# First version of a hand-synchronised four-layer conditional residual kernel with hi/lo float32r matmuls and rolled expert loops

A Trainium2 kernel in raw Bass, reviewed for correctness before it was run.

## The reference

~~~python
import numpy as np
import jax
import jax.numpy as jnp
def _softmax(x, axis=-1):
    return jax.nn.softmax(x, axis=axis)
def _gelu(x):
    return jax.nn.gelu(x, approximate=True)
def _silu(x):
    return jax.nn.silu(x)
def _sigmoid(x):
    return jax.nn.sigmoid(x)
def _layernorm(x, axis=-1, eps=1e-05):
    m = jnp.mean(x, axis=axis, keepdims=True)
    v = jnp.var(x, axis=axis, keepdims=True)
    return (x - m) / jnp.sqrt(v + eps)
def _scatter_add(tgt, idx, src, axis=0):
    return tgt.at[idx].add(src)
def _segment_sum(src, seg, n):
    return jax.ops.segment_sum(src, seg, n)
kernel_name = 'mk_cond_resid_d4_seqx_r4_8db887'
def setup_inputs(seed: int=0):
    np.random.seed(seed)
    _w = jnp.asarray
    def _rec_inputs():
        import jax
        import jax.numpy as jnp
        _rk = jax.random.key(seed)
        x = 7.22e-05 + 1 * jax.random.normal(jax.random.fold_in(_rk, 1), (4, 512, 256), jnp.float32)
        _lenS = 512 - jax.random.randint(jax.random.fold_in(_rk, 7), (4,), 0, max(1, 512 // 4) + 1, jnp.int32)
        _lenS2 = 512 - jax.random.randint(jax.random.fold_in(_rk, 8), (4,), 0, max(1, 512 // 4) + 1, jnp.int32)
        cond_8 = jax.random.uniform(jax.random.fold_in(_rk, 11), (4, 8), jnp.float32, 0.0, 0.999837)
        return (x, cond_8)
    x, cond_8 = _rec_inputs()
    def _L0_cond_setup():
        import jax, jax.numpy as jnp
        import numpy as np
        key = jax.random.key(seed)
        k1, k2, k3, k4, k5 = jax.random.split(key, 5)
        B, N, T, O, G = (32, 64, 256, 256, 8)
        x = jax.random.normal(k1, (B, N, T), dtype=jnp.float32)
        y = jax.random.uniform(k2, (B, G), dtype=jnp.float32)
        weight = jax.random.normal(k3, (G, O, T), dtype=jnp.float32) * (1.0 / np.sqrt(T))
        mask = jax.random.uniform(k4, (O, T), dtype=jnp.float32)
        bias = jax.random.normal(k5, (O,), dtype=jnp.float32)
        return {'x': x, 'y': y, 'weight': weight, 'mask': mask, 'bias': bias}
    _L0_cond_all = _L0_cond_setup()
    _L0_cond_in = {k: v for k, v in _L0_cond_all.items() if k in ('weight', 'mask', 'bias')}
    del _L0_cond_all
    def _L1_cond_setup():
        import jax, jax.numpy as jnp
        import numpy as np
        B, S, D = (16, 512, 256)
        E, H = (8, 512)
        key = jax.random.key(seed)
        ks = jax.random.split(key, 8)
        scale = 0.02
        x = jax.random.normal(ks[0], (B, S, D), dtype=jnp.float32)
        opcode_onehot = jax.random.uniform(ks[1], (B, E), dtype=jnp.float32)
        W_up = jax.random.normal(ks[2], (E, H, D), dtype=jnp.float32) * scale
        b_up = jnp.zeros((E, H), dtype=jnp.float32)
        W_gate = jax.random.normal(ks[3], (E, H, D), dtype=jnp.float32) * scale
        b_gate = jnp.zeros((E, H), dtype=jnp.float32)
        W_down = jax.random.normal(ks[4], (E, D, H), dtype=jnp.float32) * scale
        b_down = jnp.zeros((E, D), dtype=jnp.float32)
        return {'x': x, 'opcode_onehot': opcode_onehot, 'W_up': W_up, 'b_up': b_up, 'W_gate': W_gate, 'b_gate': b_gate, 'W_down': W_down, 'b_down': b_down}
    _L1_cond_all = _L1_cond_setup()
    _L1_cond_in = {k: v for k, v in _L1_cond_all.items() if k in ('W_up', 'b_up', 'W_gate', 'b_gate', 'W_down', 'b_down')}
    del _L1_cond_all
    def _L2_cond_setup():
        import jax, jax.numpy as jnp
        import numpy as np
        TOP_K = 2
        NUM_MOE_LAYERS = 12
        def _gemma_mlp(x, gate_w, up_w, down_w):
            g = jnp.einsum('bsh,hi->bsi', x, gate_w)
            u = jnp.einsum('bsh,hi->bsi', x, up_w)
            return jnp.einsum('bsi,ih->bsh', jax.nn.gelu(g, approximate=True) * u, down_w)
        key = jax.random.key(seed)
        ks = jax.random.split(key, 8)
        B, S, H, I, E = (32, 64, 256, 1024, 8)
        std = 0.02
        return {'x': jax.random.normal(ks[0], (B, S, H), jnp.float32), 'router_logits': jax.random.normal(ks[1], (B, E), jnp.float32), 'skill_gate': jax.random.normal(ks[2], (E, H, I), jnp.float32) * std, 'skill_up': jax.random.normal(ks[3], (E, H, I), jnp.float32) * std, 'skill_down': jax.random.normal(ks[4], (E, I, H), jnp.float32) * std, 'shared_gate': jax.random.normal(ks[5], (H, I), jnp.float32) * std, 'shared_up': jax.random.normal(ks[6], (H, I), jnp.float32) * std, 'shared_down': jax.random.normal(ks[7], (I, H), jnp.float32) * std}
    _L2_cond_all = _L2_cond_setup()
    _L2_cond_in = {k: v for k, v in _L2_cond_all.items() if k in ('skill_gate', 'skill_up', 'skill_down', 'shared_gate', 'shared_up', 'shared_down')}
    del _L2_cond_all
    def _L3_cond_setup():
        import jax, jax.numpy as jnp
        import numpy as np
        R = 16
        ALPHA = 32.0
        SCALING = ALPHA / R
        key = jax.random.key(seed)
        ks = jax.random.split(key, 6)
        B, T, C, O, E = (16, 375, 256, 256, 8)
        x = jax.random.normal(ks[0], (B, T, C), dtype=jnp.float32)
        w = jax.random.uniform(ks[1], (B, E), dtype=jnp.float32)
        W_base = jax.random.normal(ks[2], (O, C), dtype=jnp.float32) * 0.02
        b_base = jax.random.normal(ks[3], (O,), dtype=jnp.float32) * 0.02
        As = jax.random.normal(ks[4], (E, R, C), dtype=jnp.float32) * 0.02
        Bs = jax.random.normal(ks[5], (E, O, R), dtype=jnp.float32) * 0.02
        return {'x': x, 'w': w, 'W_base': W_base, 'b_base': b_base, 'As': As, 'Bs': Bs}
    _L3_cond_all = _L3_cond_setup()
    _L3_cond_in = {k: v for k, v in _L3_cond_all.items() if k in ('W_base', 'b_base', 'As', 'Bs')}
    del _L3_cond_all
    return {'x': x, 'cond_8': cond_8, 'L0_cond_weight': _L0_cond_in['weight'], 'L0_cond_mask': _L0_cond_in['mask'], 'L0_cond_bias': _L0_cond_in['bias'], 'L1_cond_W_up': _L1_cond_in['W_up'], 'L1_cond_b_up': _L1_cond_in['b_up'], 'L1_cond_W_gate': _L1_cond_in['W_gate'], 'L1_cond_b_gate': _L1_cond_in['b_gate'], 'L1_cond_W_down': _L1_cond_in['W_down'], 'L1_cond_b_down': _L1_cond_in['b_down'], 'L2_cond_skill_gate': _L2_cond_in['skill_gate'], 'L2_cond_skill_up': _L2_cond_in['skill_up'], 'L2_cond_skill_down': _L2_cond_in['skill_down'], 'L2_cond_shared_gate': _L2_cond_in['shared_gate'], 'L2_cond_shared_up': _L2_cond_in['shared_up'], 'L2_cond_shared_down': _L2_cond_in['shared_down'], 'L3_cond_W_base': _L3_cond_in['W_base'], 'L3_cond_b_base': _L3_cond_in['b_base'], 'L3_cond_As': _L3_cond_in['As'], 'L3_cond_Bs': _L3_cond_in['Bs']}
def reference(x, cond_8, L0_cond_weight, L0_cond_mask, L0_cond_bias, L1_cond_W_up, L1_cond_b_up, L1_cond_W_gate, L1_cond_b_gate, L1_cond_W_down, L1_cond_b_down, L2_cond_skill_gate, L2_cond_skill_up, L2_cond_skill_down, L2_cond_shared_gate, L2_cond_shared_up, L2_cond_shared_down, L3_cond_W_base, L3_cond_b_base, L3_cond_As, L3_cond_Bs):
    import jax
    import jax.numpy as jnp
    def _L0_cond_ref(x, y, weight, mask, bias):
        import jax, jax.numpy as jnp
        import numpy as np
        masked_w = weight * mask[None, :, :]
        w_bot = jnp.einsum('bg,got->bot', y, masked_w)
        return jnp.einsum('bnt,bot->bno', x, w_bot) + bias
    def _L1_cond_ref(x, opcode_onehot, W_up, b_up, W_gate, b_gate, W_down, b_down):
        import jax, jax.numpy as jnp
        import numpy as np
        B, S, D = (16, 512, 256)
        E, H = (8, 512)
        expert = jnp.argmax(opcode_onehot, axis=-1)
        wu, bu = (W_up[expert], b_up[expert])
        wg, bg = (W_gate[expert], b_gate[expert])
        wd, bd = (W_down[expert], b_down[expert])
        up = jnp.einsum('bsd,bhd->bsh', x, wu) + bu[:, None, :]
        gate = jnp.einsum('bsd,bhd->bsh', x, wg) + bg[:, None, :]
        hidden = jax.nn.silu(up) * gate
        out = jnp.einsum('bsh,bdh->bsd', hidden, wd) + bd[:, None, :]
        return out
    def _L2_cond_ref(x, router_logits, skill_gate, skill_up, skill_down, shared_gate, shared_up, shared_down):
        import jax, jax.numpy as jnp
        import numpy as np
        TOP_K = 2
        NUM_MOE_LAYERS = 12
        def _gemma_mlp(x, gate_w, up_w, down_w):
            g = jnp.einsum('bsh,hi->bsi', x, gate_w)
            u = jnp.einsum('bsh,hi->bsi', x, up_w)
            return jnp.einsum('bsi,ih->bsh', jax.nn.gelu(g, approximate=True) * u, down_w)
        B = x.shape[0]
        E = skill_gate.shape[0]
        rw = jax.nn.softmax(router_logits.astype(jnp.float32), axis=-1)
        w, sel = jax.lax.top_k(rw, TOP_K)
        w = w / w.sum(axis=-1, keepdims=True)
        w = w.astype(x.dtype)
        scale = 1.0 / NUM_MOE_LAYERS
        w = scale * w + (1.0 - scale) * jax.lax.stop_gradient(w)
        dense_w = jnp.zeros((B, E), x.dtype).at[jnp.arange(B)[:, None], sel].add(w)
        def step(acc, params):
            g, u, d, we = params
            return (acc + we[:, None, None] * _gemma_mlp(x, g, u, d), None)
        out, _ = jax.lax.scan(step, jnp.zeros_like(x), (skill_gate, skill_up, skill_down, dense_w.T))
        out = out + _gemma_mlp(x, shared_gate, shared_up, shared_down)
        return out
    def _L3_cond_ref(x, w, W_base, b_base, As, Bs):
        import jax, jax.numpy as jnp
        import numpy as np
        R = 16
        ALPHA = 32.0
        SCALING = ALPHA / R
        out = jnp.einsum('btc,oc->bto', x, W_base) + b_base
        h = jnp.einsum('btc,erc->bter', x, As)
        lora = jnp.einsum('bter,eor,be->bto', h, Bs, w)
        return out + lora * SCALING
    x = x + _L0_cond_ref(x, cond_8, L0_cond_weight, L0_cond_mask, L0_cond_bias)
    x = x + _L1_cond_ref(x, cond_8, L1_cond_W_up, L1_cond_b_up, L1_cond_W_gate, L1_cond_b_gate, L1_cond_W_down, L1_cond_b_down)
    x = x + _L2_cond_ref(x, cond_8, L2_cond_skill_gate, L2_cond_skill_up, L2_cond_skill_down, L2_cond_shared_gate, L2_cond_shared_up, L2_cond_shared_down)
    x = x + _L3_cond_ref(x, cond_8, L3_cond_W_base, L3_cond_b_base, L3_cond_As, L3_cond_Bs)
    return x
_drawn_inputs = setup_inputs
def setup_inputs(seed=0):
    import zlib
    import numpy as np
    out = dict(_drawn_inputs(seed))
    spreads = {'L1_cond_b_up': (0.0, 0.8), 'L1_cond_b_gate': (0.0, 0.8), 'L1_cond_b_down': (0.0, 0.1)}
    factors = {'L3_cond_b_base': 5.68}
    for name, (base, spread) in spreads.items():
        noise = np.random.default_rng([zlib.crc32(name.encode()), seed]).standard_normal(out[name].shape)
        drawn = base * np.exp(spread * noise) if base else spread * noise
        out[name] = jnp.asarray(drawn.astype(out[name].dtype))
    for name, factor in factors.items():
        out[name] = (out[name] * factor).astype(out[name].dtype)
    return out
~~~

## The kernel

A first version; none has passed the check yet.

The kernel keeps all four batch rows in SBUF, feature-major, and runs the mask-weighted layer, the argmax expert MLP, the top-2 plus shared MoE and the LoRA layer as one software-pipelined stream over 112 weight tiles. Except in the LoRA product, each fp32 matmul operand is split into a rounded float32r part and a float32r remainder, and three products recover near-fp32 accuracy. Routing is computed on VectorE, and SP loads the chosen expert indices into registers to address the weight DMAs. Layer 2 is rolled into per-engine loops whose semaphore targets are computed from the loop index, while layer 3 weight preparation is folded into the last unit.

~~~python
from contextlib import ExitStack
import numpy as np
import concourse.bass as bass
from concourse import mybir
F32 = mybir.dt.float32
F32R = mybir.dt.float32r
I32 = mybir.dt.int32
ALU = mybir.AluOpType
ACT = mybir.ActivationFunctionType
AX = mybir.AxisListType
P = 128
B, T, D = 4, 512, 256
E = 8
CB = D // P
H1, H2 = 512, 1024
TILES1, TILES2 = H1 // P, H2 // P
UNITS2 = 3
WT = 3 * D
DOWN0 = 2 * D
N1 = B * TILES1
NUNITS = B * UNITS2
RAW = 8
SPLIT = 4
AHEAD = 2
RANK = 16
LORA_SCALE = 32.0 / RANK
MOE_SCALE = 1.0 / 12
GPAIR = 2
ROUTE_OFF = -3.0e38
C_COND, C_REP, C_B0, C_B3, C_REV, NCOLS = 0, 32, 36, 38, 40, 48
BU, BG, BD, NB1 = 0, TILES1, 2 * TILES1, 2 * TILES1 + CB
def build(nc, x_d, cols_d, w0_d, mask_d, w1_d, b1_d, w2_d, base_d, lora_a_d, lora_b_d, out_d):
    ctx = ExitStack()
    with ctx:
        def sb(name, shape, dt=F32):
            return ctx.enter_context(nc.sbuf_tensor(name, shape, dt))
        def psum(name, shape):
            return ctx.enter_context(nc.psum_tensor(name, shape, F32))
        def sem(name):
            return ctx.enter_context(nc.semaphore(name))
        x = sb("x", [P, B, CB, T])
        x_hi = sb("x_hi", [P, B * CB * T], F32R)
        x_lo = sb("x_lo", [P, B * CB * T], F32R)
        act = sb("act", [P, 2, T])
        hid = sb("hid", [P, 2, T])
        hid_hi = sb("hid_hi", [P, 2, T], F32R)
        hid_lo = sb("hid_lo", [P, 2, T], F32R)
        raw = sb("raw", [P, RAW, WT])
        w_hi = sb("w_hi", [P, SPLIT, WT], F32R)
        w_lo = sb("w_lo", [P, SPLIT, WT], F32R)
        w0 = sb("w0", [P, E, CB * D])
        mask = sb("mask", [P, CB * D])
        w0_sum = sb("w0_sum", [P, B, CB * D])
        w0_term = sb("w0_term", [P, CB * D])
        w0_masked = sb("w0_masked", [P, CB * D])
        w0_hi = sb("w0_hi", [P, CB * D], F32R)
        w0_lo = sb("w0_lo", [P, CB * D], F32R)
        base = sb("base", [P, CB * D])
        lora_a = sb("lora_a", [P, D])
        lora_b = sb("lora_b", [P, D])
        lora_bw = sb("lora_bw", [P, 2, D])
        w3 = sb("w3", [P, 2, CB * D])
        w3_hi = sb("w3_hi", [P, B, CB * D], F32R)
        w3_lo = sb("w3_lo", [P, B, CB * D], F32R)
        cols = sb("cols", [P, NCOLS])
        b1 = sb("b1", [P, B, NB1])
        r_eq = sb("r_eq", [P, B, E])
        r_rank = sb("r_rank", [P, B, E])
        r_one = sb("r_one", [P, 2, B, E])
        r_cond2 = sb("r_cond2", [P, B, E])
        r_exp = sb("r_exp", [P, B, E])
        r_prob = sb("r_prob", [P, B, E])
        r_max = sb("r_max", [P, 2, B])
        r_pick = sb("r_pick", [P, 2, B])
        r_sum = sb("r_sum", [P, B])
        r_inv = sb("r_inv", [P, B])
        r_two = sb("r_two", [P, 2, B])
        r_tot = sb("r_tot", [P, B])
        r_w = sb("r_w", [P, B, UNITS2])
        r_w12 = sb("r_w12", [P, B, UNITS2])
        unit_w = sb("unit_w", [P, B, UNITS2])
        expert_f = sb("expert_f", [P, B, UNITS2])
        expert = sb("expert", [P, NUNITS], I32)
        act_ps = psum("act_ps", [P, 2, T])
        lin_ps = psum("lin_ps", [P, 2, T])
        acc_ps = psum("acc_ps", [P, CB, T])
        aux_ps = psum("aux_ps", [P, CB, T])
        cols_in = sem("cols_in")
        x_in = [sem(f"x_in{b}") for b in range(B)]
        w0_in = [sem(f"w0_in{g}") for g in range(E // GPAIR)]
        mask_in = sem("mask_in")
        b1_in = [sem(f"b1_in{b}") for b in range(B)]
        l3_in = sem("l3_in")
        raw_in = [sem(f"raw_in{s}") for s in range(RAW)]
        out_stored = sem("out_stored")
        route = sem("route")
        route_exp = sem("route_exp")
        expert_ready = sem("expert_ready")
        unit_w_ready = sem("unit_w_ready")
        w0_step = sem("w0_step")
        w0_pool = sem("w0_pool")
        w0_summed = sem("w0_summed")
        w0_masked_ready = sem("w0_masked_ready")
        w0_hi_ready = sem("w0_hi_ready")
        w0_lo_ready = sem("w0_lo_ready")
        l0_done = sem("l0_done")
        l0_added = sem("l0_added")
        x_hi_ready = [sem(f"x_hi_ready{layer}") for layer in range(4)]
        x_lo_ready = [sem(f"x_lo_ready{layer}") for layer in range(4)]
        w_hi_ready = sem("w_hi_ready")
        w_lo_ready = sem("w_lo_ready")
        act_done = sem("act_done")
        lin_done = sem("lin_done")
        act_ready = sem("act_ready")
        hid_ready = sem("hid_ready")
        hid_hi_ready = sem("hid_hi_ready")
        hid_lo_ready = sem("hid_lo_ready")
        down_done = sem("down_done")
        unit_added = sem("unit_added")
        lora_bw_ready = sem("lora_bw_ready")
        lora_done = sem("lora_done")
        w3_ready = sem("w3_ready")
        w3_hi_ready = sem("w3_hi_ready")
        w3_lo_ready = sem("w3_lo_ready")
        l3_done = sem("l3_done")
        l3_added = sem("l3_added")
        def x_part(t, b, c):
            if isinstance(b, int):
                return t[:, (b * CB + c) * T:(b * CB + c + 1) * T]
            return t[:, bass.ds(b * (CB * T) + c * T, T)]
        def x_row(t, b):
            if isinstance(b, int):
                return t[:, b * CB * T:(b + 1) * CB * T]
            return t[:, bass.ds(b * (CB * T), CB * T)]
        x_flat = x[:, :, :, :].rearrange("p b c t -> p (b c t)")
        def cond(b, e):
            return cols[:, C_COND + b * E + e:C_COND + b * E + e + 1]
        def tile2(k, i):
            return k * TILES2 + (N1 + i)
        L3_BANKS = [aux_ps, None, None, acc_ps]
        def l3_bank(b, m):
            if b in (1, 2):
                return (act_ps if m == 0 else lin_ps)[:, b - 1, :]
            return L3_BANKS[b][:, m, :]
        block = ctx.enter_context(nc.Block())
        @block.sync
        def _(sp):
            def load_tile(n, j, src):
                if not isinstance(n, int) or n >= RAW:
                    sp.wait_ge(w_hi_ready, n - (RAW - 1))
                    sp.wait_ge(w_lo_ready, n - (RAW - 1))
                sp.dma_start(raw[:, j, :], src).then_inc(raw_in[j], 16)
            sp.dma_start(cols[:, :], cols_d).then_inc(cols_in, 16)
            sp.dma_start(x_row(x_flat, 0), x_d[0]).then_inc(x_in[0], 16)
            for g in range(0, E, GPAIR):
                sp.dma_start(w0[:, g:g + GPAIR, :], w0_d[:, g:g + GPAIR, :]).then_inc(w0_in[g // GPAIR], 16)
            sp.dma_start(mask[:, :], mask_d).then_inc(mask_in, 16)
            sp.wait_ge(expert_ready, 1)
            for b in range(B):
                e = sp.value_load(expert[0:1, b * UNITS2:b * UNITS2 + 1], min_val=0, max_val=E - 1)
                sp.dma_start(b1[:, b, :], b1_d[bass.ds(e, 1), :, :].rearrange("a p n -> (a p) n")).then_inc(b1_in[b], 16)
                for i in range(TILES1):
                    n = b * TILES1 + i
                    load_tile(n, n % RAW, w1_d[bass.ds(e, 1), i, :, :].rearrange("a p n -> (a p) n"))
                    if n in (1, 3, 5):
                        r = (n + 1) // 2
                        sp.dma_start(x_row(x_flat, r), x_d[r]).then_inc(x_in[r], 16)
            with sp.Fori(0, NUNITS) as k:
                e = sp.value_load(expert[0:1, bass.ds(k, 1)], min_val=0, max_val=E)
                for i in range(TILES2):
                    load_tile(tile2(k, i), i, w2_d[bass.ds(e, 1), i, :, :].rearrange("a p n -> (a p) n"))
            sp.dma_start(base[:, :], base_d).then_inc(l3_in, 16)
            sp.dma_start(lora_a[:, :], lora_a_d).then_inc(l3_in, 16)
            sp.dma_start(lora_b[:, :], lora_b_d).then_inc(l3_in, 16)
            for b in range(B):
                for m in range(CB):
                    sp.wait_ge(l3_added, b * CB + m + 1)
                    sp.dma_start(out_d[b, :, m, :], x[:, b, m, :]).then_inc(out_stored, 16)
            sp.wait_ge(out_stored, 16 * B * CB)
        @block.tensor
        def _(pe):
            def product(out, hi, lo, cols_of, mov_hi, mov_lo, first, last, done=None):
                n = len(cols_of)
                for q, c in enumerate(cols_of):
                    pe.matmul(out, hi[:, c:c + P], mov_hi[q], start=first and q == 0, stop=False)
                    pe.matmul(out, hi[:, c:c + P], mov_lo[q], start=False, stop=False)
                    mm = pe.matmul(out, lo[:, c:c + P], mov_hi[q], start=False, stop=last and q == n - 1)
                if done is not None:
                    mm.then_inc(done, 1)
            def up(n, j, xh, xl):
                hi, lo = w_hi[:, j % SPLIT, :], w_lo[:, j % SPLIT, :]
                pe.wait_ge(w_hi_ready, n + 1)
                pe.wait_ge(w_lo_ready, n + 1)
                if not isinstance(n, int) or n >= 2:
                    pe.wait_ge(act_ready, n - 1)
                product(act_ps[:, j % 2, :], hi, lo, [c * P for c in range(CB)], xh, xl, True, True, act_done)
                if not isinstance(n, int) or n >= 2:
                    pe.wait_ge(hid_ready, n - 1)
                product(lin_ps[:, j % 2, :], hi, lo, [D + c * P for c in range(CB)], xh, xl, True, True, lin_done)
            def down(n, j, first, last, unit):
                pe.wait_ge(hid_lo_ready, n + 1)
                if first and not (isinstance(unit, int) and unit == 0):
                    pe.wait_ge(unit_added, unit)
                hi, lo = w_hi[:, j % SPLIT, :], w_lo[:, j % SPLIT, :]
                for m in range(CB):
                    product(acc_ps[:, m, :], hi, lo, [DOWN0 + m * P], [hid_hi[:, j % 2, :]], [hid_lo[:, j % 2, :]],
                            first, last, down_done if m == CB - 1 else None)
            def x_parts(b):
                return [x_part(x_hi, b, c) for c in range(CB)], [x_part(x_lo, b, c) for c in range(CB)]
            def layer0(b):
                pe.wait_ge(x_hi_ready[0], b + 1)
                pe.wait_ge(x_lo_ready[0], b + 1)
                pe.wait_ge(w0_hi_ready, b + 1)
                pe.wait_ge(w0_lo_ready, b + 1)
                if b >= 1:
                    pe.wait_ge(l0_added, b)
                xh, xl = x_parts(b)
                for m in range(CB):
                    product(aux_ps[:, m, :], w0_hi[:, :], w0_lo[:, :], [c * D + m * P for c in range(CB)],
                            xh, xl, True, True, l0_done if m == CB - 1 else None)
            def lora(b):
                if b == 0:
                    pe.wait_ge(l3_in, 48)
                    pe.wait_ge(l0_added, B)
                else:
                    pe.wait_ge(w3_ready, b)
                pe.wait_ge(lora_bw_ready, b + 1)
                for c in range(CB):
                    mm = pe.matmul(aux_ps[:, 0, c * D:(c + 1) * D], lora_a[:, c * P:(c + 1) * P],
                                   lora_bw[:, b % 2, :], start=True, stop=True)
                mm.then_inc(lora_done, 1)
            def layer3(b):
                pe.wait_ge(x_hi_ready[3], b + 1)
                pe.wait_ge(x_lo_ready[3], b + 1)
                pe.wait_ge(w3_hi_ready, b + 1)
                pe.wait_ge(w3_lo_ready, b + 1)
                if b == B - 1:
                    pe.wait_ge(unit_added, B + NUNITS)
                xh, xl = x_parts(b)
                for m in range(CB):
                    product(l3_bank(b, m), w3_hi[:, b, :], w3_lo[:, b, :], [c * D + m * P for c in range(CB)],
                            xh, xl, True, True, l3_done)
            layer0(0)
            for n in range(N1):
                b, i = divmod(n, TILES1)
                if i == 0:
                    pe.wait_ge(x_hi_ready[1], b + 1)
                    pe.wait_ge(x_lo_ready[1], b + 1)
                up(n, n % RAW, *x_parts(b))
                if n >= 1:
                    down(n - 1, (n - 1) % RAW, (n - 1) % TILES1 == 0, i == 0, (n - 1) // TILES1)
                if i == 1 and b + 1 < B:
                    layer0(b + 1)
            def unit2(k, row, last=False):
                pe.wait_ge(x_hi_ready[2], row + 1)
                pe.wait_ge(x_lo_ready[2], row + 1)
                xh, xl = x_parts(row)
                for i in range(TILES2):
                    up(tile2(k, i), i, xh, xl)
                    down(tile2(k, i - 1), (i - 1) % RAW, i == 1, i == 0, k + B)
                    if last and 1 <= i <= B:
                        lora(i - 1)
            with pe.Fori(0, NUNITS - 1) as k:
                unit2(k, pe.snap(k // UNITS2))
            unit2(NUNITS - 1, B - 1, last=True)
            layer3(0)
            down(tile2(NUNITS, -1), RAW - 1, False, True, None)
            for b in range(1, B):
                layer3(b)
        @block.scalar
        def _(act_e):
            def split_weights(n, j):
                act_e.wait_ge(raw_in[j], 16 * (n // RAW + 1) if isinstance(n, int) else n * 2 + (16 - 2 * j))
                if not isinstance(n, int) or n >= SPLIT:
                    act_e.wait_ge(down_done, n - (SPLIT - 1))
                act_e.activation(w_hi[:, j % SPLIT, :], raw[:, j, :], ACT.Copy).then_inc(w_hi_ready, 1)
            def activate(n, j, func, bias):
                act_e.wait_ge(act_done, n + 1)
                if not isinstance(n, int) or n >= 2:
                    act_e.wait_ge(hid_ready, n - 1)
                act_e.activation(act[:, j % 2, :], act_ps[:, j % 2, :], func, bias=bias).then_inc(act_ready, 1)
            def split_hidden(n, j):
                act_e.wait_ge(hid_ready, n + 1)
                if not isinstance(n, int) or n >= 2:
                    act_e.wait_ge(down_done, n - 1)
                act_e.activation(hid_hi[:, j % 2, :], hid[:, j % 2, :], ACT.Copy).then_inc(hid_hi_ready, 1)
            def split_x(b, layer):
                act_e.activation(x_row(x_hi, b), x_row(x_flat, b), ACT.Copy).then_inc(x_hi_ready[layer], 1)
            def split_w0(b):
                act_e.wait_ge(w0_masked_ready, b + 1)
                if b >= 1:
                    act_e.wait_ge(l0_done, b)
                act_e.activation(w0_hi[:, :], w0_masked[:, :], ACT.Copy).then_inc(w0_hi_ready, 1)
            act_e.wait_ge(route, 3)
            act_e.activation(r_exp[:, :, :], r_prob[:, :, :], ACT.Exp).then_inc(route_exp, 1)
            act_e.wait_ge(x_in[0], 16)
            split_x(0, 0)
            split_weights(0, 0)
            split_w0(0)
            split_weights(1, 1)
            act_e.wait_ge(l0_added, 1)
            split_x(0, 1)
            for n in range(N1):
                b, i = divmod(n, TILES1)
                if i == 0:
                    act_e.wait_ge(b1_in[b], 16)
                activate(n, n % RAW, ACT.Silu, b1[:, b, BU + i:BU + i + 1])
                split_weights(n + AHEAD, (n + AHEAD) % RAW)
                split_hidden(n, n % RAW)
                if i == 0 and b + 1 < B:
                    split_w0(b + 1)
                    act_e.wait_ge(x_in[b + 1], 16)
                    split_x(b + 1, 0)
                if i == 1 and b >= 1:
                    act_e.wait_ge(unit_added, b)
                    split_x(b - 1, 2)
                if i == 2 and b + 1 < B:
                    act_e.wait_ge(l0_added, b + 2)
                    split_x(b + 1, 1)
            def unit2(k, first=False, last=False):
                for i in range(TILES2):
                    n = tile2(k, i)
                    activate(n, i, ACT.Gelu_apprx_tanh, 0.0)
                    if not last or i + AHEAD < TILES2:
                        split_weights(tile2(k, i + AHEAD), (i + AHEAD) % RAW)
                    split_hidden(n, i)
                    if first and i == 1:
                        act_e.wait_ge(unit_added, B)
                        split_x(B - 1, 2)
                    if last and 2 <= i < 2 + B:
                        act_e.wait_ge(w3_ready, i - 1)
                        act_e.activation(w3_hi[:, i - 2, :], w3[:, i % 2, :], ACT.Copy).then_inc(w3_hi_ready, 1)
                    if last and 3 <= i < 2 + B:
                        split_x(i - 3, 3)
            unit2(0, first=True)
            with act_e.Fori(1, NUNITS - 1) as k:
                unit2(k)
            unit2(NUNITS - 1, last=True)
            act_e.wait_ge(unit_added, B + NUNITS)
            split_x(B - 1, 3)
        @block.vector
        def _(dve):
            step = [0]
            def routed(ins):
                step[0] += 1
                ins.then_inc(route, 1)
                dve.wait_ge(route, step[0])
            c8 = cols[:, C_COND:C_COND + B * E].rearrange("p (b e) -> p b e", b=B)
            rev = cols[:, C_REV:C_REV + E].rearrange("p (a e) -> p a e", a=1).to_broadcast([P, B, E])
            def each(t):
                return t.rearrange("p (b a) -> p b a", a=1).to_broadcast([P, B, E])
            def pick(q, values):
                if q:
                    routed(dve.tensor_reduce(r_max[:, q, :], values, AX.X, ALU.max))
                routed(dve.tensor_tensor(r_eq[:, :, :], values, each(r_max[:, q, :]), ALU.is_ge))
                routed(dve.tensor_tensor(r_rank[:, :, :], r_eq[:, :, :], rev, ALU.mult))
                routed(dve.tensor_reduce(r_pick[:, q, :], r_rank[:, :, :], AX.X, ALU.max))
                routed(dve.tensor_tensor(r_one[:, q, :, :], rev, each(r_pick[:, q, :]), ALU.is_equal))
            def routing():
                dve.wait_ge(cols_in, 16)
                routed(dve.memset(expert_f[:, :, :], float(E)))
                routed(dve.tensor_reduce(r_max[:, 0, :], c8, AX.X, ALU.max))
                routed(dve.tensor_tensor(r_prob[:, :, :], c8, each(r_max[:, 0, :]), ALU.subtract))
                pick(0, c8)
                routed(dve.scalar_tensor_tensor(out=r_cond2[:, :, :].rearrange("p b e -> p (b e)"),
                                                in0=r_one[:, 0, :, :].rearrange("p b e -> p (b e)"), scalar=ROUTE_OFF,
                                                in1=cols[:, C_COND:C_COND + B * E], op0=ALU.mult, op1=ALU.add))
                pick(1, r_cond2[:, :, :])
                for q in range(2):
                    routed(dve.tensor_scalar(expert_f[:, :, q], r_pick[:, q, :], -1.0, float(E), ALU.mult, ALU.add))
                dve.tensor_copy(expert[:, :], expert_f[:, :, :].rearrange("p b u -> p (b u)")).then_inc(expert_ready, 1)
            def routing_weights():
                dve.wait_ge(route_exp, 1)
                routed(dve.tensor_reduce(r_sum[:, :], r_exp[:, :, :], AX.X, ALU.add))
                routed(dve.reciprocal(r_inv[:, :], r_sum[:, :]))
                routed(dve.tensor_tensor(r_prob[:, :, :], r_exp[:, :, :], each(r_inv[:, :]), ALU.mult))
                routed(dve.memset(unit_w[:, :, :], 1.0))
                for q in range(2):
                    routed(dve.tensor_tensor(r_rank[:, :, :], r_prob[:, :, :], r_one[:, q, :, :], ALU.mult))
                    routed(dve.tensor_reduce(r_two[:, q, :], r_rank[:, :, :], AX.X, ALU.add))
                routed(dve.tensor_tensor(r_tot[:, :], r_two[:, 0, :], r_two[:, 1, :], ALU.add))
                routed(dve.reciprocal(r_inv[:, :], r_tot[:, :]))
                for q in range(2):
                    routed(dve.tensor_tensor(r_w[:, :, q], r_two[:, q, :], r_inv[:, :], ALU.mult))
                    routed(dve.tensor_scalar(r_w12[:, :, q], r_w[:, :, q], MOE_SCALE, None, ALU.mult))
                    last = dve.scalar_tensor_tensor(out=unit_w[:, :, q], in0=r_w[:, :, q], scalar=1.0 - MOE_SCALE,
                                                    in1=r_w12[:, :, q], op0=ALU.mult, op1=ALU.add)
                last.then_inc(unit_w_ready, 1)
                dve.wait_ge(unit_w_ready, 1)
            sums = [0]
            def sum_w0(rows, gs):
                for g in gs:
                    dve.wait_ge(w0_in[g // GPAIR], 16)
                    if g >= 1:
                        dve.wait_ge(w0_step, sums[0])
                    for b in rows:
                        if g == 0:
                            ins = dve.tensor_scalar(w0_sum[:, b, :], w0[:, g, :], cond(b, g), None, ALU.mult)
                        else:
                            ins = dve.scalar_tensor_tensor(out=w0_sum[:, b, :], in0=w0[:, g, :], scalar=cond(b, g),
                                                           in1=w0_sum[:, b, :], op0=ALU.mult, op1=ALU.add)
                        sums[0] += 1
                        ins.then_inc(w0_step, 1)
            def split_w0(b):
                dve.wait_ge(w0_hi_ready, b + 1)
                dve.tensor_tensor(w0_lo[:, :], w0_masked[:, :], w0_hi[:, :].bitcast(F32),
                                  ALU.subtract).then_inc(w0_lo_ready, 1)
            def split_weights(n, j, part, parts=2):
                a, z = part * WT // parts, (part + 1) * WT // parts
                if part == 0:
                    dve.wait_ge(w_hi_ready, n + 1)
                ins = dve.tensor_tensor(w_lo[:, j % SPLIT, a:z], raw[:, j, a:z],
                                        w_hi[:, j % SPLIT, a:z].bitcast(F32), ALU.subtract)
                if part == parts - 1:
                    ins.then_inc(w_lo_ready, 1)
            def hidden(n, j, bias):
                dve.wait_ge(act_ready, n + 1)
                dve.wait_ge(lin_done, n + 1)
                if bias is None:
                    ins = dve.tensor_tensor(hid[:, j % 2, :], lin_ps[:, j % 2, :], act[:, j % 2, :], ALU.mult)
                else:
                    ins = dve.scalar_tensor_tensor(out=hid[:, j % 2, :], in0=lin_ps[:, j % 2, :], scalar=bias,
                                                   in1=act[:, j % 2, :], op0=ALU.add, op1=ALU.mult)
                ins.then_inc(hid_ready, 1)
            def split_hidden(n, j):
                dve.wait_ge(hid_hi_ready, n + 1)
                dve.tensor_tensor(hid_lo[:, j % 2, :], hid[:, j % 2, :], hid_hi[:, j % 2, :].bitcast(F32),
                                  ALU.subtract).then_inc(hid_lo_ready, 1)
            def split_x(b, layer):
                dve.wait_ge(x_hi_ready[layer], b + 1)
                dve.tensor_tensor(x_row(x_lo, b), x_row(x_flat, b), x_row(x_hi, b).bitcast(F32),
                                  ALU.subtract).then_inc(x_lo_ready[layer], 1)
            def add_l0(b):
                dve.wait_ge(l0_done, b + 1)
                for m in range(CB):
                    ins = dve.scalar_tensor_tensor(out=x[:, b, m, :], in0=aux_ps[:, m, :],
                                                   scalar=cols[:, C_B0 + m:C_B0 + m + 1], in1=x[:, b, m, :],
                                                   op0=ALU.add, op1=ALU.add)
                ins.then_inc(l0_added, 1)
            def add_l1(b):
                dve.wait_ge(down_done, (b + 1) * TILES1)
                for m in range(CB):
                    ins = dve.scalar_tensor_tensor(out=x[:, b, m, :], in0=acc_ps[:, m, :],
                                                   scalar=b1[:, b, BD + m:BD + m + 1], in1=x[:, b, m, :],
                                                   op0=ALU.add, op1=ALU.add)
                ins.then_inc(unit_added, 1)
            def add_l2(k, row):
                dve.wait_ge(down_done, tile2(k, TILES2))
                uw = unit_w[:, :, :].rearrange("p b u -> p (b u)")
                w = uw[:, k:k + 1] if isinstance(k, int) else uw[:, bass.ds(k, 1)]
                ins = dve.scalar_tensor_tensor(out=x_row(x_flat, row), in0=acc_ps[:, :, :].rearrange("p c t -> p (c t)"),
                                               scalar=w, in1=x_row(x_flat, row), op0=ALU.mult, op1=ALU.add)
                ins.then_inc(unit_added, 1)
            def add_l3(b):
                for m in range(CB):
                    dve.wait_ge(l3_done, b * CB + m + 1)
                    dve.scalar_tensor_tensor(out=x[:, b, m, :], in0=l3_bank(b, m),
                                             scalar=cols[:, C_B3 + m:C_B3 + m + 1], in1=x[:, b, m, :],
                                             op0=ALU.add, op1=ALU.add).then_inc(l3_added, 1)
            routing()
            routing_weights()
            sum_w0([0, 1], range(E))
            dve.wait_ge(mask_in, 16)
            dve.wait_ge(w0_step, sums[0])
            dve.tensor_tensor(w0_masked[:, :], w0_sum[:, 0, :], mask[:, :], ALU.mult).then_inc(w0_masked_ready, 1)
            sum_w0([2], range(1))
            split_w0(0)
            split_weights(0, 0, 0, 1)
            sum_w0([2], range(1, 4))
            add_l0(0)
            split_weights(1, 1, 0, 1)
            split_x(0, 1)
            dve.wait_ge(w0_step, sums[0])
            dve.engine_nop().then_inc(w0_summed, 1)
            for n in range(N1):
                b, i = divmod(n, TILES1)
                if i == 0:
                    dve.wait_ge(b1_in[b], 16)
                hidden(n, n % RAW, b1[:, b, BG + i:BG + i + 1])
                split_weights(n + AHEAD, (n + AHEAD) % RAW, 0)
                split_hidden(n, n % RAW)
                split_weights(n + AHEAD, (n + AHEAD) % RAW, 1)
                if i == 0 and b + 1 < B:
                    split_w0(b + 1)
                if b == 0 and i in (1, 2):
                    sum_w0([2], range(2 * i + 2, 2 * i + 4))
                if b == 0 and i == 3:
                    dve.wait_ge(w0_step, sums[0])
                    dve.engine_nop().then_inc(w0_summed, 1)
                if i == 0 and b >= 1:
                    add_l1(b - 1)
                if i == 1 and b >= 1:
                    split_x(b - 1, 2)
                if i == 2 and b + 1 < B:
                    add_l0(b + 1)
                if i == 3 and b + 1 < B:
                    split_x(b + 1, 1)
            def unit2(k, row, first=False, last=False):
                for i in range(TILES2):
                    n = tile2(k, i)
                    ahead = not last or i + AHEAD < TILES2
                    hidden(n, i, None)
                    if ahead:
                        split_weights(tile2(k, i + AHEAD), (i + AHEAD) % RAW, 0)
                    split_hidden(n, i)
                    if ahead:
                        split_weights(tile2(k, i + AHEAD), (i + AHEAD) % RAW, 1)
                    if i == 0:
                        if first:
                            add_l1(B - 1)
                        else:
                            add_l2(k - 1, row)
                    if first and i == 1:
                        split_x(B - 1, 2)
                    if last and i < B:
                        if i == 0:
                            dve.wait_ge(l3_in, 48)
                        if i >= 2:
                            dve.wait_ge(lora_done, i - 1)
                        dve.tensor_scalar(lora_bw[:, i % 2, :], lora_b[:, :], cols[:, C_REP + i:C_REP + i + 1],
                                          LORA_SCALE, ALU.mult, ALU.mult).then_inc(lora_bw_ready, 1)
                    if last and 2 <= i < 2 + B:
                        b = i - 2
                        dve.wait_ge(lora_done, b + 1)
                        if b >= 2:
                            dve.wait_ge(w3_hi_ready, b - 1)
                        dve.tensor_tensor(w3[:, i % 2, :], aux_ps[:, 0, :], base[:, :], ALU.add).then_inc(w3_ready, 1)
                    if last and 3 <= i < 3 + B:
                        b = i - 3
                        dve.wait_ge(w3_hi_ready, b + 1)
                        dve.tensor_tensor(w3_lo[:, b, :], w3[:, b % 2, :], w3_hi[:, b, :].bitcast(F32),
                                          ALU.subtract).then_inc(w3_lo_ready, 1)
                    if last and 4 <= i < 3 + B:
                        split_x(i - 4, 3)
            unit2(0, None, first=True)
            with dve.Fori(1, NUNITS - 1) as k:
                unit2(k, dve.snap((k - 1) // UNITS2))
            unit2(NUNITS - 1, B - 1, last=True)
            dve.wait_ge(w3_hi_ready, B)
            add_l2(NUNITS - 1, B - 1)
            add_l3(0)
            split_x(B - 1, 3)
            for b in range(1, B):
                add_l3(b)
        @block.gpsimd
        def _(pool):
            def split_x(b):
                pool.wait_ge(x_hi_ready[0], b + 1)
                pool.tensor_tensor(x_row(x_lo, b), x_row(x_flat, b), x_row(x_hi, b).bitcast(F32),
                                   ALU.subtract).then_inc(x_lo_ready[0], 1)
            def mask_w0(b):
                pool.wait_ge(w0_lo_ready, b)
                pool.tensor_tensor(w0_masked[:, :], w0_sum[:, b, :], mask[:, :],
                                   ALU.mult).then_inc(w0_masked_ready, 1)
            split_x(0)
            pool.wait_ge(mask_in, 16)
            pool.wait_ge(w0_summed, 1)
            mask_w0(1)
            split_x(1)
            b, done = B - 1, 0
            for g in range(E):
                pool.wait_ge(w0_in[g // GPAIR], 16)
                if g == 0:
                    pool.wait_ge(cols_in, 16)
                dst = w0_sum[:, b, :] if g == 0 else w0_term[:, :]
                pool.tensor_scalar(dst, w0[:, g, :], cond(b, g), None, ALU.mult).then_inc(w0_pool, 1)
                done += 1
                pool.wait_ge(w0_pool, done)
                if g >= 1:
                    pool.tensor_tensor(w0_sum[:, b, :], w0_sum[:, b, :], w0_term[:, :], ALU.add).then_inc(w0_pool, 1)
                    done += 1
                    pool.wait_ge(w0_pool, done)
                if g == 4:
                    pool.wait_ge(w0_summed, 2)
                    mask_w0(2)
                    split_x(2)
            mask_w0(3)
            split_x(3)
def kernel(x, cond_8, L0_cond_weight, L0_cond_mask, L0_cond_bias, L1_cond_W_up, L1_cond_b_up, L1_cond_W_gate,
           L1_cond_b_gate, L1_cond_W_down, L1_cond_b_down, L2_cond_skill_gate, L2_cond_skill_up, L2_cond_skill_down,
           L2_cond_shared_gate, L2_cond_shared_up, L2_cond_shared_down, L3_cond_W_base, L3_cond_b_base, L3_cond_As,
           L3_cond_Bs):
    import concourse.bacc as bacc
    from concourse.bass_utils import run_bass_kernel_spmd
    def arr(a):
        return np.asarray(a)
    def in_blocks(a):
        a = np.swapaxes(arr(a), -1, -2)
        a = a.reshape(*a.shape[:-2], CB, P, a.shape[-1])
        return np.swapaxes(a, -3, -2)
    def tiles(a, lin, down):
        n, _, h = a.shape
        both = [w.reshape(n, CB, P, h // P, P).transpose(0, 3, 2, 1, 4).reshape(n, h // P, P, D) for w in (a, lin)]
        return np.concatenate([*both, down.reshape(n, h // P, P, D)], axis=-1)
    def swap(a):
        return np.swapaxes(arr(a), -1, -2)
    def with_shared(skill, shared):
        return np.concatenate([arr(skill), arr(shared)[None]], axis=0)
    cond = arr(cond_8)
    cols = np.zeros((P, NCOLS), np.float32)
    cols[:, C_COND:C_COND + B * E] = cond.reshape(1, B * E)
    cols[:, C_REP:C_REP + B] = np.repeat(cond.T, RANK, axis=0)
    cols[:, C_B0:C_B0 + CB] = arr(L0_cond_bias).reshape(CB, P).T
    cols[:, C_B3:C_B3 + CB] = arr(L3_cond_b_base).reshape(CB, P).T
    cols[:, C_REV:C_REV + E] = np.arange(E, 0, -1, dtype=np.float32)
    b1 = np.concatenate([arr(L1_cond_b_up).reshape(E, TILES1, P), arr(L1_cond_b_gate).reshape(E, TILES1, P),
                         arr(L1_cond_b_down).reshape(E, CB, P)], axis=1).transpose(0, 2, 1)
    arrays = {
        "x_in": arr(x).reshape(B, T, CB, P).transpose(0, 3, 2, 1),
        "cols_in": cols,
        "w0_in": in_blocks(L0_cond_weight).transpose(1, 0, 2, 3).reshape(P, E, CB * D),
        "mask_in": in_blocks(L0_cond_mask).reshape(P, CB * D),
        "w1_in": tiles(swap(L1_cond_W_up), swap(L1_cond_W_gate), swap(L1_cond_W_down)),
        "b1_in": b1,
        "w2_in": tiles(with_shared(L2_cond_skill_gate, L2_cond_shared_gate),
                       with_shared(L2_cond_skill_up, L2_cond_shared_up),
                       with_shared(L2_cond_skill_down, L2_cond_shared_down)),
        "base_in": in_blocks(L3_cond_W_base).reshape(P, CB * D),
        "lora_a_in": arr(L3_cond_As).reshape(E * RANK, D),
        "lora_b_in": swap(L3_cond_Bs).reshape(E * RANK, D),
    }
    arrays = {name: np.ascontiguousarray(a) for name, a in arrays.items()}
    nc = bacc.Bacc("TRN2", target_bir_lowering=False, num_devices=1)
    args = [nc.dram_tensor(name, a.shape, F32, kind="ExternalInput").ap() for name, a in arrays.items()]
    out = nc.dram_tensor("out", (B, P, CB, T), F32, kind="ExternalOutput").ap()
    build(nc, *args, out)
    r = run_bass_kernel_spmd(nc, [arrays], core_ids=[0])
    return r.results[0]["out"].transpose(0, 3, 2, 1).reshape(B, T, D)
~~~

## The check

The check is the build for the chip, then a run in the instruction-level simulator with its race detector on. The run must end, and the outputs must be finite and agree with the reference within bounds. The ways it can end:

A. it passes
B. a data race: two accesses to the same memory (SBUF, PSUM or DRAM) that nothing orders, a PSUM bank conflict among them
C. a semaphore race: a wait that different increments can meet, or an increment or clear that is not ordered with a wait and can change what the wait sees
D. deadlock or hang: instructions wait on each other for ever, whether the build finds the cycle, the simulator stops, or the run times out
E. NaN or inf turns up in an output or on the way
F. wrong values: finite, but they differ from the reference by more than the check allows
G. a read of memory that was never written or still holds another tile's data, or an access out of bounds
H. the build refuses the kernel: no space, an operand or instruction that the hardware rules do not allow, or a check of the builder such as low-precision accumulation
I. the chip stops the program with an error

## The review, before the run

**Weight tiles.** SP refills a raw slot after `sp.wait_ge(w_hi_ready, n - (RAW - 1))` and the same wait on `w_lo_ready`, so both readers of tile n-8 are done. ACT's register-valued wait `n * 2 + (16 - 2 * j)` with n = 8q+j gives 16(q+1), which equals the integer form. Each slot reaches 14·16 = 224. `w_hi` reuse waits `down_done >= n-3`, meaning down(n-4) has finished. `w_lo` follows through `w_hi_ready`.

**Tile pipeline.** PE reuses `act_ps` after `act_ready >= n-1` and `lin_ps` after `hid_ready >= n-1`; both cover tile n-2, the same bank. `act` is guarded by `hid_ready`. `hid_hi` and `hid_lo` are guarded by `down_done >= n-1`. PE's order up(n-1), down(n-2), up(n) means the look-ahead split of tile n+2 closes no cycle.

**acc_ps.** The first down of unit k waits `unit_added >= k+4`: four from layer 1, one per finished unit. `add_l2` waits `down_done >= 8k+24`, and unit k's last tile is 8k+23. Inside the loop DVE adds unit k-1 into row (k-1)//3, and the last unit adds unit 10 into row 3. All are correct.

**Loop ranges.** PE covers k = 0..10 and then 11. ACT and DVE cover 0, then 1..10, then 11. SP covers 0..11. Tile 15 is finished by PE at k=0, i=0, and tile 111 after `layer3(0)`.

**Layer 0.** `w0_masked` passes from DVE to Pool only after `w0_lo_ready`, which follows ACT's read. The two incrementers of `w0_masked_ready` are therefore ordered. Row 2's sum is released by the second `w0_summed`, at n=3, before ACT needs it at n=4. DVE accumulation steps wait on `w0_step`, Pool steps on `w0_pool`.

**x, x_hi, x_lo.** Each re-split follows `l0_added` or `unit_added`, which themselves follow PE's last read. DVE reads back its own `x` only after ACT's `x_hi_ready`, so same-engine RAW is covered.

**Layer 3.** `lora(b)` waits `w3_ready >= b` before overwriting `aux_ps`. Its two `start=True` halves share a bank, but each is a complete group; the Trainium skill's PSUM page says the flag clears bits, not data. `layer3(0)` rewrites `aux_ps[:,0]` with no direct wait on the fourth `w3` read. PE has already waited `hid_lo_ready >= 111`, signalled by DVE at i=6, after that read at i=5. Rows 1 and 2 use `act_ps` and `lin_ps` after `hid_lo_ready >= 112`; row 3 waits `unit_added >= 16`. The waits in unit 11, traced for i=0..7, always find their producer earlier.

**DMA semaphores.** `l3_in` is awaited only at its full 48 and `out_stored` only at its full 128, so no partial count can be mistaken.

**Space.** SBUF use is about 172 KiB per partition, below the roughly 208 KiB usable on the Trainium skill's SBUF page. PSUM uses exactly eight banks. About 62 semaphores are used.

**Layouts and numerics.** `in_blocks`, `tiles`, the bias columns and the repeated LoRA condition match the reference contractions. First-index ties are handled by the descending `rev`. The shared expert is index 8 with weight 1. `ROUTE_OFF` stays finite. The remainder `x - hi` is formed in fp32 before rounding.

**Least trusted.** The builder surface deserves the least trust. `sp.dma_start(x_row(x_flat, 0), x_d[0])` pairs [128,1024] with [128,2,512]: equal counts, different rank. The rolled loop also needs `snap(k // UNITS2)`, a division by three, and `uw[:, bass.ds(k, 1)]`, a register-offset pointer scalar. If any of these is refused, the failure comes at build. Nothing in the code shows a refusal, and the ordering holds everywhere it was traced.

Chances: A 62%, B 6%, C 3%, D 4%, E 1%, F 5%, G 2%, H 16%, I 1%.

Forecast: A

## The result

The version passed the check.

## Why

The pass says the build accepted the kernel, the run ended, the race detector reported nothing and the outputs agreed. No run with a part left out is shown, so the mechanism below is read from the code, and every slip named is not run.

**Raw slots.** ACT waits `n * 2 + (16 - 2 * j)`. With n = 8q + j this is 16(q + 1), exactly what slot j's semaphore holds after its load of tile n. SP refills only after `sp.wait_ge(w_hi_ready, n - (RAW - 1))` and the same wait on `w_lo_ready`, so each slot has at most one DMA in flight. If the `2 * j` term were dropped, ACT would wait for 16q + 16 + 2j before splitting tile n. SP's later load of tile n + 8 would wait for `w_hi_ready` to reach n + 1, which only that split gives. For j ≥ 1 both would stand for ever.

**Split slots.** Tile n takes slot n mod 4. `act_e.wait_ge(down_done, n - (SPLIT - 1))` asks for n - 3 finished downs, so tile n - 4 is done. ACT's wait in `activate` for tile n - 2 already implies this: it needs `act_done` from up(n - 2), which PE issues after down(n - 4). A bound lower by one would therefore still leave the reuse ordered, through PE's program order.

**acc_ps.** PE's first down of unit k waits `unit_added` at k + 4: four adds from layer 1 and k from units 0 to k - 1. `add_l2` for unit k waits `tile2(k, TILES2)` = 8k + 24 downs, and unit k ends with tile 8k + 23. Leaving `+ B` out of `k + B` would let PE restart the banks before DVE had drained them.

**Repeated sums into one row.** `add_l2` reads x that the previous `add_l2` wrote on the same engine. Its `unit_added` increment releases PE's first down of the next unit. DVE's next add waits for that unit's last `down_done`. The semaphore chain closes the read-after-write.

**aux_ps in the last unit.** `layer3(0)` overwrites the bank from which DVE adds the fourth LoRA product, at i = 5. At i = 5 ACT waits `w3_ready` for `i - 1` = 4. ACT's later `split_hidden` at i = 6 (tile 88 + 16 + 6 = 110) raises `hid_hi_ready` to 111. DVE waits for that and raises `hid_lo_ready` to 111, which PE's `down` of tile 110 needs before `layer3(0)`.

**w0_masked.** DVE writes row 0 and Pool writes rows 1 to 3. `pool.wait_ge(w0_lo_ready, b)` follows DVE's read, and DVE's `split_w0` itself waits `w0_hi_ready`, so ACT's read is done too. Without the wait Pool's write of row 3 could overtake DVE's read of row 2; for rows 1 and 2 the `w0_summed` waits also come after DVE's read of the row before.

**Numbers.** The three-product split, the expert index from `rev`, and index 8 with weight 1 for the shared expert match the reference. The pass confirms them only for the inputs checked, and the margin to the bounds is not shown.

**Builder forms.** Nothing on the pages guarantees that DMA operands of different rank, `snap(k // UNITS2)` and `uw[:, bass.ds(k, 1)]` are accepted. The pass decides this for the forms used here.

## On a chip

The chip evaluates `Silu`, `Gelu_apprx_tanh` and `Exp` from piecewise cubic tables, each generated to a per-function error budget, as the Trainium skill's page on ScalarE activation LUTs says. How the chip rounds a write into a float32r tile, on which the high and low split depends, is stated by nothing shown.

## The review in hindsight

The forecast of A was right. It was decided by counting: the raw-slot wait reduced to 16(q+1), the four-slot reuse bound, and k + 4 adds against 8k + 24 downs.

Two steps were looser than the code. "DVE reads back its own `x` only after ACT's `x_hi_ready`" does not cover successive `add_l2` calls on one row, which have no split between them. What orders them is `unit_added` to PE, then `down_done` back to DVE. For `layer3(0)` the review leaned on DVE program order, "after that read at i=5", although a full semaphore chain runs through ACT's `w3_ready` wait and `hid_hi_ready`. Both conclusions stand.

The statement that unit 11's waits "always find their producer earlier" was given without its numbers. The 16% on a build refusal was a fair place for doubt, since no page settles those operand forms.

## What to carry to other kernels

When a loop is rolled and its semaphore targets become expressions of the index, rewrite each as a count and compare it with the unrolled form and with the increments made before that trip. For an in-place sum repeated on one engine, find a semaphore path from each add to the next, because the Trainium skill's VectorE page says the pipeline drain does not make a same-engine read-after-write safe. Give each DMA slot in flight its own semaphore, or wait only for the full total of a shared one, as the skill's DMA page explains.
